# A change to a kernel

A Trainium2 kernel in raw Bass. Each change is traced through the code before it is run; then its result is given, and at the end why.

## The inputs

From the reference program:

~~~python
kernel_name = 'mk_perceiver_d2_seqx_r8_e2c65c'
~~~

The reference program's inputs, by name, type and shape:

~~~text
x: float32 [4, 128, 128]
ctx_1024: float32 [4, 2048, 128]
L0_xattn_Wq: float32 [128, 128]
L0_xattn_bq: float32 [128]
L0_xattn_Wk: float32 [128, 128]
L0_xattn_bk: float32 [128]
L0_xattn_Wv: float32 [128, 128]
L0_xattn_bv: float32 [128]
L0_xattn_Wo: float32 [128, 128]
L0_xattn_bo: float32 [128]
L0_attn_W_in: float32 [128, 512]
L0_attn_conv_w: float32 [256, 1, 4]
L0_attn_conv_b: float32 [256]
L0_attn_W_x: float32 [256, 40]
L0_attn_W_dt: float32 [8, 256]
L0_attn_b_dt: float32 [256]
L0_attn_A_log: float32 [256, 16]
L0_attn_D: float32 [256]
L0_attn_W_out: float32 [256, 128]
L0_ffn_w_gate: float32 [512, 128]
L0_ffn_w_up: float32 [512, 128]
L0_ffn_w_down: float32 [128, 512]
L1_xattn_Wg: float32 [128, 128]
L1_xattn_bg: float32 [128]
L1_xattn_Wo: float32 [128, 128]
L1_xattn_bo: float32 [128]
L1_attn_w_qkv: float32 [384, 128]
L1_attn_w_proj: float32 [128, 128]
L1_attn_b_proj: float32 [128]
L1_attn_rel_bias_table: float32 [32, 16]
L1_ffn_W1: float32 [512, 128]
L1_ffn_b1: float32 [512]
L1_ffn_W2: float32 [128, 512]
L1_ffn_b2: float32 [128]
~~~

## The kernel

This version passes the check below. Parts that the changes do not touch are left out, as marked.

~~~python
from contextlib import ExitStack
import concourse.bass as bass
from concourse import mybir
ALU = mybir.AluOpType
ACT = mybir.ActivationFunctionType
F32 = mybir.dt.float32
BF16 = mybir.dt.bfloat16
AX = mybir.AxisListType.X
P = 128
NB = 4
D = 128
T = NB * P
NH, HD = 16, 8
HG = 4
NG = NH // HG
KEYS = 2048
NC = KEYS // P
DH = 2
NS = 16
DTR = 8
CONV = 4
INNER = 512
IC = INNER // P
NDA = 4
# ... lines 25 to 33 left out
EARLY = [("x", T), ("ident", P), ("wqT", D), ("wkT", D), ("wvT", D)]
COLS = [("bq", 1), ("bk", 1), ("bv", 1), ("head_mask", HG), ("conv_b", DH), ("b_dt", DH), ("d_skip", DH),
        ("a_log", DH * NS), ("b1", IC), ("bg", 1), ("one_hot", BC), ("woT", D), ("head_rows", D)]
LATE = [("w_in", 4 * P), ("w_x", DH * DBC), ("w_dt", DH * P), ("w_out", DH * D), ("w_gateT", INNER),
        ("w_upT", INNER), ("w_downT", INNER), ("w1T", INNER), ("w2T", INNER), ("wgT", D), ("wo1", D),
        ("wqkvT", 3 * D), ("w_projT", D), ("bias_table", NH), ("bias_hot", 2 * P)]
ROWS = ["bo0", "bo1", "b_proj", "b2"]
LAG = 2
INVERSE, INVERSE_T, VALUES, SCALE, PROJECT, ADD, RSTD, NORM, TURN = 6, 7, 8, 9, 10, 11, 11, 12, 13
def due(t, stage):
    b = (t - stage) // NG
    return b if (t - stage) % NG == 0 and 0 <= b < NB else None
STEPS = NG * (NB - 1) + TURN + 1, 4 * NB
# ... lines 47 to 56 stand in the diff
        out[name] = (at, at + width)
        at += width
    return out, at
def two_layers(nc, early, cols, late, rows, ctx_T, taps, ctx, out):
    st = ExitStack()
    with st:
        def sb(name, shape, dt=F32):
            return st.enter_context(nc.sbuf_tensor(name, shape, dt))
# ... lines 65 to 75 left out
        def C(name, i=0, n=1):
            return cols_sb[:, co[name][0] + i:co[name][0] + i + n]
        def L(name):
            return late_sb[:, la[name][0]:la[name][1]]
        def row(name):
            return rows_sb[:, ROWS.index(name), :]
        ident = E("ident")
# ... lines 83 to 113 left out
        def turn(branch, shape, dt=F32, at=None):
# ... lines 115 to 118 left out
            at = used.get(branch, 0) if at is None else at
            used[branch] = at + words
            assert used[branch] <= REGION, (branch, used[branch])
            flat = region[:, at:at + words]
# ... lines 123 to 129 left out
        wz = turn("heads", [2, HG, NG, HG, HD], at=used["ssm"])
# ... lines 131 to 137 left out
        w_tap = turn("ssm", [CONV, DH * P])
        xn_pad = turn("ssm", [NB, CONV - 1 + P])
        used["ssm"] = loop_at + 4 * T
        sp = turn("ssm", [DH, 3, T])
        bc_rest = turn("ssm", [T])
        dt_low = turn("ssm", [T])
        state = turn("ssm", [3, T], at=loop_at)
        c_sb = turn("ssm", [2, T])
        read = turn("ssm", [3, T])
        skip = turn("skip", [DH, P], at=loop_at + 12 * T)
        y2 = turn("ssm", [DH, T])
# ... lines 149 to 154 stand in the diff
        w_tmp = sb("w_tmp", [P, INNER])
        q_heads = turn("heads", [HG, T], at=8960)
        probs_T = turn("heads", [2 * NG, HG, P])
        w_names = ["w_gateT", "w_upT", "w_downT", "w1T", "w2T"]
        wq = [sb(f"wq_{n}", [P, INNER], BF16) for n in w_names]
        w_pair = sb("w_pair", [2, 1])
        w_diag = sb("w_diag", [2, 2])
        q_abs = sb("q_abs", [P, NB])
        q_step = sb("q_step", [P, NB])
        q_inv = sb("q_inv", [P, NB])
        q_mul = sb("q_mul", [P, NB])
# ... lines 166 to 206 left out
        bank = [st.enter_context(nc.psum_tensor(f"bank{i}", [P, 512], F32)) for i in range(8)]
# ... lines 208 to 216 left out
            return bank[2 if v == 2 * NB - 1 else 7]
        def turned_xn(n, b):
            at = bank[[7 - b % 2 * 4, 6 if b else 7, 5 + b % 2, 7 if b == 3 else b][n]]
            return at[:, 3 * P:4 * P] if n == 1 else at[:, b * P:b * P + P]
        def turned_xq(b):
            return bank[0 if b % 2 else 7][:, 0:P // 2].bitcast(BF16)
        def kv_bank(v, i):
# ... lines 224 to 230 stand in the diff
            bc_hi bc_parts dt_sb dt_ps sp_abs sp_exp dt_base delta delta_rest du du_rest read_last skip a_neg pads k_pads b_ps c_ps c_sb
            decay drive drive_pe b_tok_ps b_tok duT duT_sb du_B state read y y2 out_ps q_mul q_rnd h_mul h_rnd xq q_gate xqT xqT_sb gate_ps up_ps silu
            hid hq hqT hqT_sb down g_ps g_sb g_scores c_gate_ps c_gate row_max shift p2 p2T p2T_sb mix mix_sb
            fin ext ext_ps ext_row rng z_inv z_out xnT_all xq8 hid_ps hid_sb h_round h_clip h_q h_q_last down8""".split()
        S = {n: sem("s_" + n) for n in names}
        ctx_T_in = [sem(f"s_ctx_T_in{b}") for b in range(NB)]
        ctx_T_rest_in = sem("s_ctx_T_rest_in")
        ctx_in = [sem(f"s_ctx_in{b}") for b in range(NB)]
        def done(ins, name):
            return ins.then_inc(S[name], 1)
        block = st.enter_context(nc.Block())
        @block.sync
        def _(sp_):
            sp_.dma_start(early_sb[:, :], early).then_inc(S["early_in"], 16)
            for half, here in ((slice(0, NC // 2), ctx_T_in[0]), (slice(NC // 2, NC), ctx_T_rest_in)):
                sp_.dma_start(ctx_T_sb[:, 0, half, :], ctx_T[0][:, half, :]).then_inc(here, 16)
            sp_.dma_start(cols_sb[:, :], cols).then_inc(S["cols_in"], 16)
            for b in range(1, NB):
                sp_.dma_start(ctx_T_sb[:, b, :, :], ctx_T[b]).then_inc(ctx_T_in[b], 16)
            sp_.dma_start(rows_sb[:, :, :].rearrange("p r d -> p (r d)"),
# ... lines 251 to 256 stand in the diff
            sp_.wait_ge(S["state"], 2)
            skewed = bass.AP(bias_dram, 0, [[P * (REL + 2), NH], [REL + 2, P], [1, REL]])
            sp_.dma_start(skewed, bias_vec[:, None, 0:REL].to_broadcast([NH, P, REL])).then_inc(S["bias_out"], 16)
            sp_.wait_ge(S["bias_out"], 16)
            sp_.wait_ge(S["x_ready"], 3 * NB)
            by_query = bass.AP(bias_dram, P - 1, [[REL + 1, P], [P * (REL + 2), NH], [1, P]])
            sp_.dma_start(rel_bias[:, :, :], by_query).then_inc(S["bias_in"], 16)
            for b in (0, 2):
                sp_.wait_ge(S["x_ready"], 5 * NB + b + 1)
                sp_.dma_start(out[b], X[6][:, b, :]).then_inc(S["stored"], 16)
            sp_.wait_ge(S["stored"], 16 * NB)
        @block.gpsimd
        def _(pool):
# ... lines 270 to 274 left out
            done(pool.memset(ones[:, :], 1.0), "ones_set")
            link(pool.memset(wz[:, :, :, :, :, :].rearrange("p i j g k d -> p (i j g k d)"), 0.0))
            done(pool.memset(v_heads[:, :, :, :, :, :].rearrange("p b j g k d -> p (b j g k d)"), 0.0), "pads")
            done(pool.memset(xn_pad[:, :, 0:CONV - 1], 0.0), "pads")
            done(pool.memset(decay[:, :, 0:T:P], 0.0), "pads")
            pool.wait_ge(S["early_in"], 16)
            for i, name in enumerate(("wkT", "wvT")):
# ... lines 282 to 284 left out
            def add_bias(i, name):
                pool.wait_ge(S["rows_in"], 16)
                if i:
                    pool.wait_ge(S["x_ready"], NB * i)
                else:
                    pool.wait_ge(S["early_in"], 16)
                done(pool.tensor_tensor(xb[:, :, :], X[i], row(name)[:, None, :].to_broadcast([P, NB, D]), ALU.add),
                     "xb_ready")
            add_bias(0, "bo0")
            pool.wait_ge(S["late_in"], 16)
            pool.wait_ge(S["taps_in"], 16)
            for j in range(CONV):
                done(pool.tensor_tensor(w_tap[:, j, :], L("w_in")[:, 0:DH * P], w_tap[:, j, :], ALU.mult), "w_tap")
            pool.wait_ge(S["w_scaled"], 1)
            def quantise_weight(i):
# ... lines 300 to 302 left out
                link(pool.tensor_scalar(w_tmp[:, :], L(w_names[i]), w_inv[:, i:i + 1], ROUND, ALU.mult, ALU.add))
                link(pool.tensor_scalar(w_tmp[:, :], w_tmp[:, :], ROUND + top_q, ROUND - top_q, ALU.min, ALU.max))
                done(pool.tensor_scalar(wq[i][:, :], w_tmp[:, :], -ROUND, 1.0, ALU.add, ALU.mult), "w_quant")
# ... lines 306 to 309 left out
            done(pool.tensor_tensor(delta[:, 1, :], du[:, 1, :], sp[:, 1, 1, :], ALU.add), "delta_rest")
            pool.wait_ge(S["delta_rest"], 1)
            pool.wait_ge(S["u"], DH * len(SSM_GROUPS))
            done(pool.tensor_tensor(du[:, 1, :], delta[:, 1, :], u[:, 1, :], ALU.mult), "du_rest")
            for k in range(NS * DH - 1):
# ... lines 315 to 319 left out
                done(pool.tensor_tensor(read[:, k % 3, :], state[:, k % 3, :], c_sb[:, n % 2, :], ALU.mult), "read")
# ... lines 321 to 326 left out
        def _(act):
            steps = [0]
            def link(ins):
                done(ins, "act_step")
                steps[0] += 1
                act.wait_ge(S["act_step"], steps[0])
            def rsqrt_var(i, b):
                act.wait_ge(S["ln_mv"], NB * i + b + 1)
                link(act.activation(lnv[:, b:b + 1], mv[:, b, 1:2], ACT.Ln, bias=eps_col[:, :]))
                done(act.activation(rstd[:, b:b + 1], lnv[:, b:b + 1], ACT.Exp, scale=-0.5), "ln_rstd")
            def copy_xn_T(n, b):
                act.wait_ge(S["xnT"], NB * n + b + 1)
                dst = xn_pad[:, b, CONV - 1:] if n == 1 else xn_T[:, b * P:b * P + P]
                if n == 1:
                    act.wait_ge(S["pads"], 2)
                done(act.activation(dst, turned_xn(n, b), ACT.Copy), "xnT_sb")
            def keys(v):
                act.wait_ge(S["kv_ps"], 2 * v + 2 if v else 1)
                act.wait_ge(S["k_pads"], 1)
                for g in range(NG):
                    rows = slice(32 * g, 32 * g + 32)
                    ins = act.activation(k_groups[rows, g, v * P:v * P + P], bank[6][rows, 0:P], ACT.Identity,
                                         bias=C("bk")[rows, :])
                    if v == 0 and g < NG - 1:
                        done(ins, "k_first")
                done(ins, "k_sb")
            def values(v):
                act.wait_ge(S["kv_ps"], 2 * v + 2)
                done(act.activation(v_T[:, :], kv_bank(v, 1)[:, P:2 * P], ACT.Identity, bias=C("bv")), "vT_sb")
# ... lines 356 to 364 stand in the diff
            def gates(i):
                b0, b1, _, (gate_bank, at) = SSM_GROUPS[i]
                n = (b1 - b0) * P
                act.wait_ge(S["gates_ps"], i + 1)
                done(act.activation(gate[:, :, b0 * P:b1 * P],
                                    bank[gate_bank][:, at:at + DH * n].rearrange("p (h t) -> p h t", h=DH),
                                    ACT.Silu), "gate_sb")
            def heads_out(v):
                act.wait_ge(S["pv"], v + 1)
                if v >= 1:
                    act.wait_ge(S["attn"], v)
                done(act.activation(o_T[:, :], bank[5][:, 0:P], ACT.Copy), "o_sb")
            def self_keys(b):
                act.wait_ge(S["kv_ps"], 2 * NB + 1 + b // (NB - 1))
                for g in range(NG):
                    rows = slice(32 * g, 32 * g + 32)
                    ins = act.activation(k_groups[rows, g, b * P:b * P + P], bank[6][rows, b * P:b * P + P], ACT.Copy)
                done(ins, "k_sb")
            def attention(ph):
                for t in range(STEPS[ph]):
                    if ph == 0 and t % NG == 3 and t // NG + 1 < NB:
                        keys(t // NG + 1)
                    if t < 4 * NB:
# ... lines 388 to 394 left out
                        src = bank[t % 3][:, :].rearrange("p (h k) -> p h k", h=HG) if ph == 0 else neg_biased[:, t % 3]
                        for j in range(HG):
                            h = HG * g + j
                            ins = act.activation(probs[:, w % 4, j, :], src[:, j, :], ACT.Exp,
                                                 bias=neg_max[:, w % 4, j:j + 1], scale=1.0 if ph == 0 else -1.0,
# ... lines 400 to 418 left out
            act.wait_ge(S["early_in"], 16)
            act.wait_ge(S["eps_set"], 1)
# ... lines 421 to 426 left out
            act.wait_ge(S["cols_in"], 16)
# ... lines 428 to 430 left out
            done(act.activation(one_hot_b[:, :], C("one_hot", 0, BC), ACT.Copy), "consts")
            done(act.activation(ident_b[:, :], ident, ACT.Copy), "consts")
            done(act.activation(ident_255[:, :], ident[0:2 * IC, 0:2 * IC], ACT.Copy, scale=INV255), "consts")
            a_rates = a_neg[:, :, :].rearrange("p a n -> p (a n)")
            link(act.activation(a_rates, C("a_log", 0, DH * NS), ACT.Exp))
            done(act.activation(a_rates, a_rates, ACT.Copy, scale=-1.0), "a_neg")
            attention(0)
# ... lines 438 to 445 stand in the diff
            act.wait_ge(S["dbc_ps"], 1)
            done(act.activation(dt_low[96:96 + DTR, :], bank[6][96:96 + DTR, :], ACT.Copy), "dt_sb")
            done(act.activation(bc_parts[:, :], bank[6][0:3 * BC, :], ACT.Copy), "bc_hi")
            act.preload_act_table_set("natural_log_exp_and_others")
            for hf in range(DH):
                act.wait_ge(S["dt_ps"], hf + 1)
                done(act.activation(sp[:, hf, 0, :], bank[4 + hf][:, :], ACT.Abs, bias=C("b_dt", hf)), "sp_abs")
            for hf in range(DH):
                act.wait_ge(S["sp_abs"], hf + 1)
                link(act.activation(sp[:, hf, 2, :], sp[:, hf, 0, :], ACT.Exp, scale=-1.0))
                done(act.activation(sp[:, hf, 1, :], sp[:, hf, 2, :], ACT.Ln, bias=1.0), "sp_exp")
# ... lines 457 to 477 left out
            for k in range(NS * DH):
# ... lines 479 to 485 left out
                dst = decay[:, k % NDA, :].rearrange("p (b t) -> p b t", b=NB)[:, :, 1:]
                src = delta[:, hf, :].rearrange("p (b t) -> p b t", b=NB)[:, :, 1:]
                done(act.activation(dst, src, ACT.Exp, scale=a_neg[:, hf, n:n + 1]), "decay")
# ... lines 489 to 500 left out
            for b in range(NB):
                act.wait_ge(S["q_mul"], b // 2 + 1)
                done(act.activation(q_rnd[:, b, :], xn[:, b, :], ACT.Identity, scale=q_mul[:, b:b + 1],
                                    bias=round_col[:, :]), "q_rnd")
# ... lines 505 to 507 left out
            def silu(b):
                act.wait_ge(S["q_gate"], 1)
                act.wait_ge(S["gate_ps"], b + 1)
                done(act.activation(sw[:, b, :], bank[1 + b % 2][:, :], ACT.Silu, scale=q_gate[:, b:b + 1]), "silu")
            def round_hidden(b):
                act.wait_ge(S["h_mul"], b // 2 + 1)
                done(act.activation(h_rnd[:, b, :], hid[:, b, :], ACT.Identity, scale=h_mul[:, b:b + 1],
                                    bias=round_col[:, :]), "h_rnd")
# ... lines 516 to 557 left out
            for b in range(NB):
                act.wait_ge(S["shift"], b + 1)
                for g in range(4):
# ... lines 561 to 564 left out
                    done(act.activation(p2[:, b % 2, g, :], bank[g][:, :], ACT.Exp, bias=shift[:, b:b + 1],
# ... lines 566 to 583 left out
            for c in range(IC):
                act.wait_ge(S["hid_ps"], c + 1)
                done(act.activation(h_T[:, c, :], bank[c][:, :], ACT.Gelu, scale=zs[:, 0, 5:6],
                                    bias=C("b1", c)), "hid_sb")
            act.wait_ge(S["z_inv"], 2)
            for c in range(IC - 1):
                done(act.activation(h_r1[:, c, :], h_T[:, c, :], ACT.Identity, scale=zs[:, 1, 1:2], bias=round_col[:, :]),
                     "h_round")
            act.wait_ge(S["h_clip"], 1)
            done(act.activation(h_q[:, IC - 1, :], h_r2[:, IC - 1, :], ACT.Identity, bias=neg_round[:, :]), "h_q_last")
            for b in (1, 3):
                act.wait_ge(S["x_ready"], 5 * NB + b + 1)
                act.dma_start(out[b], X[6][:, b, :]).then_inc(S["stored"], 16)
        @block.vector
        def _(dve):
            steps = [0]
            def link(ins):
                done(ins, "dve_step")
                steps[0] += 1
                dve.wait_ge(S["dve_step"], steps[0])
            def mark(ins):
                done(ins, "dve_step")
                steps[0] += 1
                return steps[0]
            def after(step):
                dve.wait_ge(S["dve_step"], step)
# ... lines 610 to 614 left out
            def normed(i, b):
                dve.wait_ge(S["ln_rstd"], NB * i + b + 1)
                done(dve.tensor_scalar(xn[:, b, :], X[i][:, b, :], mv[:, b, 0:1], rstd[:, b:b + 1],
                                       ALU.subtract, ALU.mult), "xn")
            def place_values(b, src):
                src = src.rearrange("p (g j d) -> p g j d", g=NG, j=HG)
                for j in range(HG):
                    ins = dve.tensor_copy(v_heads[:, b, j, :, j, :], src[:, :, j, :])
                return ins
            def keys_values(v):
                dve.wait_ge(S["v_tok_ps"], v + 1)
                done(place_values(v, v_tok_at(v)), "v_sb")
            def reduce_weight(i):
                dve.wait_ge(S["late_in"], 16)
                done(dve.tensor_reduce(w_red[:, i:i + 1], L(w_names[i]), AX, ALU.add if i < 3 else ALU.max,
                                       apply_absolute_value=True), "w_red")
            def weight_sums():
                dve.wait_ge(S["bias_vec"], 1)
                done(dve.tensor_copy(bias_vec[:, :], bank[6][0:NH, 2 * P:4 * P]), "bias_sb")
                link(dve.tensor_reduce(w_pair[:, :], bank[6][0:2, P:2 * P], AX, ALU.max))
                link(dve.tensor_scalar(w_scale[:, 0:3], bank[6][:, 0:3], 1.0 / (INNER * D), 1e-5, ALU.mult, ALU.max))
                done(dve.tensor_scalar(w_diag[:, :], ident[0:2, 0:2], w_pair[:, 0:1], None, ALU.mult), "w_diag")
            def weight_inverses():
                dve.wait_ge(S["w_all"], 1)
                link(dve.tensor_scalar(w_scale[:, 3:5], bank[6][:, 8:10], INV127, 1e-8, ALU.mult, ALU.max))
                done(dve.reciprocal(w_inv[:, :], w_scale[:, :]), "w_scaled")
            def queries(ph, b):
                dve.wait_ge(S["q_ps"], (2 if b else 1) if ph == 0 else 3 + b // (NB - 1))
                dve.wait_ge(S["cols_in"], 16)
                cols = slice(b * P, b * P + P)
                for j in range(HG):
                    if ph == 0:
                        ins = dve.tensor_scalar(q_heads[:, j, cols], bank[5][:, cols], C("bq"), C("head_mask", j),
                                                ALU.add, ALU.mult)
                    else:
                        ins = dve.tensor_scalar(q_heads[:, j, cols], bank[5][:, cols], C("head_mask", j), None,
                                                ALU.mult)
# ... lines 652 to 658 left out
            def scaled(v):
# ... lines 660 to 663 left out
                done(dve.tensor_tensor(attn_T[:, v % 2, :], o_T[:, :], sums_bank(v)[:, P:2 * P], ALU.mult), "attn")
# ... lines 665 to 668 left out
                done(dve.reciprocal(inv_sum[:, v % 2, :], row_sum[:, v % 2, :]), "inv_sum")
            def inverse_turned(v):
                dve.wait_ge(S["invT_ps"], v + 1)
                if v >= 1:
                    dve.wait_ge(S["spread_ps"], v)
                done(dve.tensor_copy(inv_T[:, :], sums_bank(v)[0:NH, 0:P]), "invT_sb")
            def token_extremes(b):
# ... lines 676 to 681 stand in the diff
                    if t < 4 * NB:
                        w = ph * 16 + t
                        b, g = t // NG, t % NG
                        if ph == 0 and t == 3:
                            dve.wait_ge(S["pads"], 1)
                            keys_values(0)
                        dve.wait_ge(S["scores"], w + 1)
                        src = bank[t % 3][:, :].rearrange("p (h k) -> p h k", h=HG)
                        if ph == 0:
                            if w >= 4:
                                dve.wait_ge(S["probs"], w - 3)
                            done(dve.tensor_reduce(neg_max[:, w % 4, :], src, AX, ALU.max, negate=True), "neg_max")
                        else:
                            dve.wait_ge(S["bias_in"], 16)
                            dve.wait_ge(S["probs"], w - 2)
                            for j in range(HG):
                                ins = dve.tensor_tensor_reduce(neg_biased[:, t % 3, j, :], src[:, j, :],
                                                               rel_bias[:, HG * g + j, :], -1.0, HIGHEST,
                                                               ALU.add, ALU.min, neg_max[:, w % 4, j:j + 1])
# ... lines 701 to 713 left out
                    if due(t, ADD) is not None:
# ... lines 715 to 718 left out
                        done(dve.tensor_tensor(X[i_out][:, b, :], bank[5][:, 2 * P:3 * P], xb[:, b, :], ALU.add),
# ... lines 720 to 727 left out
                    if due(t, INVERSE_T) is not None:
                        inverse_turned(ph * NB + due(t, INVERSE_T))
                    if ph == 0 and t % NG == 0 and 0 < t // NG < NB:
                        keys_values(t // NG)
                    if ph == 0 and WEIGHTS <= t < WEIGHTS + 5:
                        reduce_weight(t - WEIGHTS)
                    if ph == 0 and t == WEIGHTS + 5:
# ... lines 735 to 740 stand in the diff
                dve.wait_ge(S["ext_ps"], 2 * i + 2)
                link(dve.tensor_reduce(rng[:, i, :], bank[7][:, 256:256 + 2 * IC].rearrange("p (m c) -> p m c", m=2),
                                       AX, ALU.max))
            def affine_step(i):
                z = zs[:, i, :]
                link(dve.tensor_scalar(z[:, 0:1], rng[:, i, 0:1], rng[:, i, 1:2], 1e-8, ALU.add, ALU.max))
                done(dve.reciprocal(z[:, 1:2], z[:, 0:1]), "z_inv")
                dve.wait_ge(S["z_inv"], i + 1)
            def affine_bounds(i, w):
                z = zs[:, i, :]
                at = mark(dve.tensor_scalar(z[:, 7:8], rng[:, i, 1:2], z[:, 1:2], 255.0, ALU.mult, ALU.mult))
                done(dve.tensor_tensor(z[:, 5:6], z[:, 0:1], w_scale[:, w:w + 1], ALU.mult), "z_out")
                after(at)
                link(dve.tensor_scalar(z[:, 2:3], z[:, 7:8], ROUND, ROUND, ALU.add, ALU.max))
                link(dve.tensor_scalar(z[:, 6:7], z[:, 2:3], ROUND + 255.0, -1.0, ALU.min, ALU.mult))
                mark(dve.tensor_scalar(z[:, 3:4], z[:, 6:7], 2.0 * ROUND, None, ALU.add))
                link(dve.tensor_scalar(z[:, 4:5], z[:, 6:7], 2.0 * ROUND, 255.0, ALU.add, ALU.add))
            done(dve.memset(eps_col[:, :], EPS), "eps_set")
# ... lines 759 to 761 left out
            dve.wait_ge(S["early_in"], 16)
# ... lines 763 to 777 left out
            for hf in range(DH):
                dve.wait_ge(S["sp_abs"], hf + 1)
                ins = dve.tensor_scalar(du[:, hf, :], bank[4 + hf][:, :], C("b_dt", hf), 0.0, ALU.add, ALU.max)
# ... lines 781 to 783 left out
            done(dve.tensor_tensor(delta[:, 0, :], du[:, 0, :], sp[:, 0, 1, :], ALU.add), "delta")
            dve.wait_ge(S["delta"], 1)
            dve.wait_ge(S["u"], DH * (len(SSM_GROUPS) - 1) + 1)
            done(dve.tensor_tensor(du[:, 0, :], delta[:, 0, :], u[:, 0, :], ALU.mult), "du")
            def drive(k):
# ... lines 789 to 794 left out
                done(dve.tensor_tensor(bank[3 + k % 3][:, :], du[:, hf, :], bank[spread_bank(n)][:, :], ALU.mult), "drive")
            dve.wait_ge(S["du"], 1)
            drive(0)
            for k in range(NS * DH):
# ... lines 799 to 811 left out
                done(dve.tensor_tensor_scan(state[:, k % 3, :], decay[:, k % NDA, :], bank[3 + k % 3][:, :], 0.0,
                                            ALU.mult, ALU.add), "state")
# ... lines 814 to 817 left out
            done(dve.tensor_tensor(read[:, last % 3, :], state[:, last % 3, :], c_sb[:, (NS - 1) % 2, :], ALU.mult),
                 "read_last")
            dve.wait_ge(S["gate_sb"], len(SSM_GROUPS))
            for hf in range(DH):
                dve.wait_ge(S["y"], DH * (NS - 1) + hf + 1)
                done(dve.tensor_tensor(y2[:, hf, :], bank[6 + hf][:, :], gate[:, hf, :], ALU.mult), "y2")
            for b in range(NB):
                dve.wait_ge(S["out_ps"], b + 1)
                done(dve.tensor_tensor(X[2][:, b, :], bank[b][:, 0:P], X[1][:, b, :], ALU.add), "x_ready")
                moments(2, b)
            def token_steps(src, size, step, inv, mul, pair, ready, between=()):
                cols = slice(2 * pair, 2 * pair + 2)
                between = list(between) + [None] * 3
                at = mark(dve.tensor_reduce(size[:, cols], src[:, cols, :], AX, ALU.max, apply_absolute_value=True))
                if between[0]:
                    between[0]()
                after(at)
                at = mark(dve.tensor_scalar(step[:, cols], size[:, cols], 1e-5, None, ALU.max))
                if between[1]:
                    between[1]()
                after(at)
                at = mark(dve.reciprocal(inv[:, cols], step[:, cols]))
                if between[2]:
                    between[2]()
                after(at)
                done(dve.tensor_scalar(mul[:, cols], inv[:, cols], 127.0, None, ALU.mult), ready)
# ... lines 844 to 851 left out
            done(dve.tensor_scalar(q_gate[:, :], q_step[:, :], w_scale[:, 0:1], INV127, ALU.mult, ALU.mult), "q_gate")
            link(dve.tensor_scalar(q_up[:, :], q_step[:, :], w_scale[:, 1:2], INV127, ALU.mult, ALU.mult))
            for b in range(NB):
                dve.wait_ge(S["q_rnd"], b + 1)
                done(dve.tensor_scalar(xq[:, b, :], q_rnd[:, b, :], -ROUND, None, ALU.add), "xq")
            def hidden(b):
                dve.wait_ge(S["silu"], b + 1)
                dve.wait_ge(S["up_ps"], b + 1)
                done(dve.scalar_tensor_tensor(hid[:, b, :], bank[3 + b % 2][:, :], q_up[:, b:b + 1], sw[:, b, :],
                                              ALU.mult, ALU.mult), "hid")
            def rounded(b):
                dve.wait_ge(S["h_rnd"], b + 1)
                done(dve.tensor_scalar(hq[:, b, :], h_rnd[:, b, :], -ROUND, None, ALU.add), "hq")
# ... lines 865 to 871 left out
            link(dve.tensor_scalar(h_out[:, :], h_step[:, :], w_scale[:, 2:3], INV127, ALU.mult, ALU.mult))
            rounded(2)
            rounded(3)
            for b in range(NB):
                dve.wait_ge(S["down"], b + 1)
                done(dve.scalar_tensor_tensor(X[3][:, b, :], bank[7 if b % 2 else 0][:, 0:D], h_out[:, b:b + 1],
                                              X[2][:, b, :], ALU.mult, ALU.add), "x_ready")
# ... lines 879 to 885 left out
            def shifts(b):
                dve.wait_ge(S["row_max"], 4 * b + 4)
                link(dve.tensor_reduce(top[:, b:b + 1], row_max[:, b, :], AX, ALU.max))
                link(dve.tensor_tensor(top_c[:, b:b + 1], top[:, b:b + 1], c_gate[:, b:b + 1], ALU.add))
                done(dve.tensor_tensor(shift[:, b:b + 1], c_gate[:, b:b + 1], top_c[:, b:b + 1], ALU.subtract), "shift")
            def finish_gated(b):
                dve.wait_ge(S["p2"], 4 * b + 4)
                link(dve.tensor_reduce(sums[:, b:b + 1], part_sum[:, b, :], AX, ALU.add))
# ... lines 894 to 896 left out
                done(dve.scalar_tensor_tensor(X[4][:, b, :], bank[7][:, 128 + (b % 2) * P:256 + (b % 2) * P],
                                              inv[:, b:b + 1], xb[:, b, :], ALU.mult, ALU.add), "x_ready")
# ... lines 899 to 929 left out
            def late_normed(b):
                dve.wait_ge(S["ln_rstd"], 5 * NB + b + 1)
                done(dve.tensor_scalar(xn[:, b, :], late_proj(b), mv[:, b, 0:1], rstd[:, b:b + 1],
                                       ALU.subtract, ALU.mult), "xn")
# ... lines 934 to 950 left out
            rounded_at = mark(dve.tensor_scalar(t1, bank[6][:, :], zs[:, 0, 1:2], ROUND, ALU.mult, ALU.add))
            affine_bounds(0, 3)
            after(rounded_at)
            link(dve.tensor_scalar(t2, t1, zs[:, 0, 3:4], zs[:, 0, 4:5], ALU.max, ALU.min))
            done(dve.tensor_scalar(xq_T[:, :], t2, -ROUND, None, ALU.add), "xq8")
# ... lines 956 to 963 left out
            rounded_at = mark(dve.tensor_scalar(h_r1[:, last, :], h_T[:, last, :], zs[:, 1, 1:2], ROUND,
                                                ALU.mult, ALU.add))
            affine_bounds(1, 4)
            def clip(c):
                if c == last:
                    after(rounded_at)
# ... lines 970 to 972 left out
                return done(ins, "h_clip") if c == last else mark(ins)
            def quantised(c):
                done(dve.tensor_scalar(h_q[:, c, :], h_r2[:, c, :], -ROUND, None, ALU.add), "h_q")
            first_at = clip(0)
            clip(last)
            after(first_at)
            quantised(0)
            for c in (1, 2):
                after(clip(c))
# ... lines 982 to 984 left out
            for b in range(NB):
                dve.wait_ge(S["down8"], b + 1)
                done(dve.scalar_tensor_tensor(X[6][:, b, :], bank[3 + b][:, 0:D], zs[:, 1, 5:6], xb[:, b, :],
                                              ALU.mult, ALU.add), "x_ready")
        @block.tensor
        def _(pe):
            def mm(dst, lhsT, rhs, start=True, stop=True):
                return pe.matmul(dst, lhsT, rhs, start=start, stop=stop)
            def turn_xn(i, n, b):
# ... lines 994 to 1006 left out
                done(pe.transpose(turned_xn(n, b), xn[:, b, :], ident), "xnT")
            def keep_warm(n, at):
                for _ in range(n):
                    mm(bank[at][:, 0:2 * P], ones[:, :].bitcast(BF16)[:, 0:P], ones[:, :].bitcast(BF16))
            def keys_values(v, i):
# ... lines 1012 to 1015 left out
                for j in range(HG):
                    pe.wait_ge(ctx_T_rest_in if v == 0 and j >= HG // 2 else ctx_T_in[v], 16)
                    for g in range(NG):
                        ins = mm(kv_bank(v, i)[32 * g:32 * g + 32, i * P:i * P + P],
# ... lines 1020 to 1022 left out
            def turn_values(v):
                pe.wait_ge(S["k_sb"], v + 1)
                pe.wait_ge(S["vT_sb"], v + 1)
                done(pe.transpose(v_tok_at(v), v_T[:, :], ident), "v_tok_ps")
            def weight_sums():
                pe.wait_ge(S["v_sb"], NB)
                pe.wait_ge(S["late_in"], 16)
                pe.wait_ge(S["ones_set"], 1)
                pe.wait_ge(S["w_red"], 5)
                mm(bank[6][:, 0:3], ones[:, :], w_red[:, 0:3])
                pe.transpose(bank[6][0:2, P:2 * P], w_red[:, 3:5], ident)
                done(mm(bank[6][0:NH, 2 * P:4 * P], L("bias_table")[0:NBUCKET, :], L("bias_hot")[0:NBUCKET, :]), "bias_vec")
            def spread_maxima():
                pe.wait_ge(S["w_diag"], 1)
                done(mm(bank[6][:, 8:10], ones[0:2, :], w_diag[:, :]), "w_all")
            def channels(i, part):
# ... lines 1039 to 1044 stand in the diff
                                 L("w_in")[:, (DH + hf) * P:(DH + hf + 1) * P], xn_pad[:, b0:b1, CONV - 1:])
                    done(ins, "gates_ps")
                    return
                pe.wait_ge(S["w_tap"], CONV)
                conv_bank, col = conv_at[part]
                for j in range(CONV):
                    ins = mm(bank[conv_bank][:, col:col + n], w_tap[:, j, part * P:part * P + P],
                             xn_pad[:, b0:b1, j:j + P], j == 0, j == CONV - 1)
                done(ins, "conv_ps")
            def self_queries_keys(b0, b1):
                cols = slice(b0 * P, b1 * P)
                pe.wait_ge(S["xnT_sb"], 3 * NB + b1)
                if b0:
                    pe.wait_ge(S["q_heads"], NB + b0)
                    pe.wait_ge(S["k_sb"], NB + b0)
                done(mm(bank[5][:, cols], L("wqkvT")[:, 0:D], xn_T[:, cols]), "q_ps")
                done(mm(bank[6][:, cols], L("wqkvT")[:, D:2 * D], xn_T[:, cols]), "kv_ps")
            def self_values():
                pe.wait_ge(S["xnT_sb"], 4 * NB)
                for b in range(NB):
                    ins = mm(bank[7][:, b * P:b * P + P], xn_T[:, b * P:b * P + P], L("wqkvT")[:, 2 * D:3 * D])
                done(ins, "v_ps")
            def turn_probs(w):
# ... lines 1068 to 1072 left out
                for j in range(HG):
                    ins = pe.transpose(bank[3 + w % 2][:, j * P:j * P + P], probs[:, w % 4, j, :], ident)
                done(ins, "probs_T_ps")
            def turn_inverse(ph, b):
# ... lines 1077 to 1086 left out
                done(pe.transpose(sums_bank(v)[0:NH, 0:P], inv_sum[:, v % 2, :], ident), "invT_ps")
            def heads(ph, b):
# ... lines 1089 to 1096 left out
                for j in range(HG):
                    for g in range(NG):
                        ins = mm(bank[5][32 * g:32 * g + 32, 0:P],
# ... lines 1100 to 1102 left out
            def spread_inverse(ph, b):
                v = ph * NB + b
                pe.wait_ge(S["invT_sb"], v + 1)
                done(mm(sums_bank(v)[:, P:2 * P], C("head_rows", 0, D)[0:NH, :], inv_T[:, :]), "spread_ps")
            def attention(ph):
                w_o = C("woT", 0, D) if ph == 0 else L("w_projT")
                for t in range(STEPS[ph]):
                    if t < 4 * NB:
# ... lines 1111 to 1118 left out
                        for j in range(HG):
                            ins = mm(bank[t % 3][:, j * P:j * P + P],
# ... lines 1121 to 1127 left out
                    if ph == 0 and t == 1:
                        pe.wait_ge(S["xnT_sb"], NB)
                        done(mm(bank[5][:, P:T], E("wqT"), xn_T[:, P:T]), "q_ps")
# ... lines 1131 to 1145 left out
                    if ph == 0:
                        for group, part in CHANNELS.get(t, ()):
                            channels(group, part)
# ... lines 1149 to 1154 left out
                    if due(t, PROJECT) is not None:
                        v = ph * NB + due(t, PROJECT)
                        pe.wait_ge(S["attn"], v + 1)
                        done(mm(bank[5][:, 2 * P:3 * P], attn_T[:, v % 2, :], w_o), "proj")
# ... lines 1159 to 1162 left out
            pe.wait_ge(S["ones_set"], 1)
            keep_warm(FILLS["early_in"], 7)
            pe.wait_ge(S["early_in"], 16)
            pe.wait_ge(S["wz"], HG)
            turn_xn(0, 0, 0)
            turn_xn(0, 0, 1)
            pe.wait_ge(S["xnT_sb"], 1)
# ... lines 1170 to 1177 stand in the diff
                    pe.wait_ge(S["u"], DH * i + hf + 1)
                    ins = mm(bank[6][0:DBC, cols], L("w_x")[:, hf * DBC:(hf + 1) * DBC], u[:, hf, cols],
                             hf == 0, hf == DH - 1)
            done(ins, "dbc_ps")
            pe.wait_ge(S["dt_sb"], 1)
            for hf in range(DH):
                done(mm(bank[4 + hf][:, :], L("w_dt")[96:96 + DTR, hf * P:hf * P + P], dt_low[96:96 + DTR, :]), "dt_ps")
            keep_warm(FILLS["bc_parts"], 7)
            pe.wait_ge(S["bc_parts"], 2)
            pe.wait_ge(S["consts"], 2)
            def spread_b(n):
# ... lines 1189 to 1192 left out
                else:
                    pe.wait_ge(S["gate_sb"], len(SSM_GROUPS))
                if n not in BY_PE:
                    done(mm(bank[spread_bank(n)][:, :], one_hot_b[0:3 * BC, n:n + 1].to_broadcast([3 * BC, P]),
                            bc_parts[:, :]), "b_ps")
            def spread_c(n):
                if n >= 1:
                    pe.wait_ge(S["c_sb"], n)
                done(mm(bank[2][:, :], one_hot_b[0:3 * BC, NS + n:NS + n + 1].to_broadcast([3 * BC, P]),
                        bc_parts[:, :]), "c_ps")
            def tokens_of_b():
                pe.wait_ge(S["dt_base"], 1)
                for b in range(NB):
                    for hf in range(DH):
                        ins = mm(bank[5][:, b * NS:b * NS + NS], u[:, hf, b * P:b * P + P],
                                 L("w_x")[:, hf * DBC:hf * DBC + NS], hf == 0, hf == DH - 1)
                done(ins, "b_tok_ps")
            def turn_du(hf):
# ... lines 1211 to 1214 left out
                for b in range(NB):
                    ins = pe.transpose(bank[1][:, b * P:b * P + P], du[:, hf, b * P:b * P + P], ident)
                done(ins, "duT")
            def drive(k):
# ... lines 1219 to 1221 left out
                for b in range(NB):
                    ins = pe.transpose(bank[3 + k % 3][:, b * P:b * P + P], du_B[:, b, hf, :], ident)
# ... lines 1224 to 1230 left out
            for hf in range(DH):
                mm(bank[6 + hf][:, :], skip[:, hf, :], u[:, hf, :], True, False)
            for k in range(NS * DH):
# ... lines 1234 to 1248 left out
                done(mm(bank[6 + hf][:, :], ident, read[:, k % 3, :], False, n == NS - 1), "y")
            for hf in range(DH):
                pe.wait_ge(S["y2"], hf + 1)
                for b in range(NB):
                    ins = mm(bank[b][:, 0:P], y2[:, hf, b * P:b * P + P],
                             L("w_out")[:, hf * D:hf * D + D], hf == 0, hf == DH - 1)
# ... lines 1255 to 1261 left out
            def gate_up(b):
# ... lines 1263 to 1266 left out
                done(mm(bank[1 + b % 2][:, :], xq_T[:, b * P:b * P + P], wq[0][:, :]), "gate_ps")
                if b >= 2:
                    pe.wait_ge(S["hid"], b - 1)
                done(mm(bank[3 + b % 2][:, :], xq_T[:, b * P:b * P + P], wq[1][:, :]), "up_ps")
# ... lines 1271 to 1278 left out
            def down(b):
# ... lines 1280 to 1283 left out
                for c in range(IC):
                    ins = mm(bank[7 if b % 2 else 0][:, 0:D], hq_T[:, b, c, :], wq[2][:, c * P:c * P + P],
# ... lines 1286 to 1306 left out
            def gated_queries(b):
# ... lines 1308 to 1310 left out
                done(mm(bank[4 + b % 2][:, b * P:b * P + P], L("wgT"), xn_T[:, b * P:b * P + P]), "g_ps")
            def gated_scores(b, g):
                if b >= 1:
                    pe.wait_ge(S["p2"], 4 * (b - 1) + g + 1)
                done(mm(bank[g][:, :], g_T[:, b * P:b * P + P],
                        ctx_T_sb[:, b, 4 * g:4 * g + 4, :].rearrange("p c k -> p (c k)")), "g_scores")
            def mix(b, g):
# ... lines 1318 to 1322 left out
                for c in range(4):
                    ins = mm(bank[6][:, (b % 2) * P:(b % 2) * P + P], ctx_sb[:, b, HG * c + g, :], p2_T[:, w % 4, c, :],
                             g == 0 and c == 0, g == 3 and c == 3)
                done(ins, "mix")
            def project_mix(b):
# ... lines 1328 to 1332 left out
                done(mm(bank[7][:, 128 + (b % 2) * P:256 + (b % 2) * P], mix_T[:, b % 2, :], L("wo1")), "fin")
# ... lines 1334 to 1343 left out
            for b in range(NB):
                ins = mm(bank[7][:, b:b + 1], xn_T[:, b * P:b * P + P], C("bg"))
# ... lines 1346 to 1349 left out
            for b in range(NB):
                for g in range(4):
# ... lines 1352 to 1355 left out
                    for c in range(4):
                        ins = pe.transpose(bank[4 + w % 2][:, c * P:c * P + P], p2[:, b % 2, g, c * P:c * P + P], ident)
# ... lines 1358 to 1371 left out
            def late_project(b):
# ... lines 1373 to 1375 left out
                mm(late_proj(b), ident, xb[:, b, :], True, False)
                pe.wait_ge(S["attn"], v + 1)
                done(mm(late_proj(b), attn_T[:, v % 2, :], L("w_projT"), False, True), "proj")
            def turn_last_xn(b):
                pe.wait_ge(S["xn"], 5 * NB + b + 1)
                ins = pe.transpose(bank[6][:, b * P:b * P + P], xn[:, b, :], ident)
                if b == NB - 1:
                    done(ins, "xnT_all")
            def extremes(i):
                pe.wait_ge(S["ext"], NB + i)
                done(pe.transpose(bank[7][0:2 * IC, 384:512], ext[:, i, :, :].rearrange("p m c -> p (m c)"), ident),
                     "ext_ps")
                pe.wait_ge(S["ext_row"], i + 1)
                done(mm(bank[7][:, 256:256 + 2 * IC], ext_row[:, i:i + 1].to_broadcast([2 * IC, P]), ident_255[:, :]),
# ... lines 1390 to 1401 left out
            pe.wait_ge(S["consts"], 3)
# ... lines 1403 to 1406 left out
            for c in range(IC):
                done(mm(bank[c][:, :], wq[3][:, c * P:c * P + P], xq_T[:, :]), "hid_ps")
            extremes(1)
            for i, c in enumerate((0, 1, IC - 1, 2)):
# ... lines 1411 to 1414 left out
                for b in range(NB):
                    ins = mm(bank[3 + b][:, 0:D], h_q[:, c, b * P:b * P + P], wq[4][:, c * P:c * P + P],
# ... lines 1417 to 1431 left out
def packed(inputs):
    import numpy as np
    a = {k: np.asarray(v) for k, v in inputs.items()}
    def rows_of(m, at=0):
        out = np.zeros((P, m.shape[1]), np.float32)
        out[at:at + m.shape[0]] = m
# ... lines 1438 to 1440 left out
    def col(v):
# ... lines 1442 to 1453 left out
    early = {"x": a["x"].transpose(1, 0, 2).reshape(P, T), "ident": np.eye(P, dtype=np.float32),
             "wqT": a["L0_xattn_Wq"].T, "wkT": a["L0_xattn_Wk"].T, "wvT": a["L0_xattn_Wv"].T}
    cols = {"bq": col(a["L0_xattn_bq"]), "bk": col(a["L0_xattn_bk"]), "bv": col(a["L0_xattn_bv"]), "head_mask": head_mask,
            "conv_b": col(a["L0_attn_conv_b"]),
            "b_dt": col(a["L0_attn_b_dt"]), "d_skip": col(a["L0_attn_D"]), "a_log": by_chunk(a["L0_attn_A_log"]),
            "b1": col(a["L1_ffn_b1"]), "bg": col(a["L1_xattn_bg"]), "one_hot": one_hot,
            "woT": a["L0_xattn_Wo"].T, "head_rows": head_rows}
    late = {"w_in": a["L0_attn_W_in"], "w_x": by_chunk(w_x), "w_dt": rows_of(a["L0_attn_W_dt"], 96),
# ... lines 1462 to 1467 left out
    return {
        "early": np.ascontiguousarray(np.concatenate([early[n] for n, _ in EARLY], 1)),
        "cols": np.ascontiguousarray(np.concatenate([cols[n] for n, _ in COLS], 1)),
        "late": np.ascontiguousarray(np.concatenate([late[n] for n, _ in LATE], 1)),
        "rows": np.ascontiguousarray(np.concatenate(rows)),
        "ctx_T": np.ascontiguousarray(context.reshape(NB, P, NG, HG, D).transpose(0, 4, 3, 2, 1).reshape(NB, D, NC, P)),
        "taps": np.ascontiguousarray(a["L0_attn_conv_w"].reshape(DH * P, CONV).T.reshape(-1)),
        "ctx": np.ascontiguousarray(context),
    }
def kernel(**inputs):
    import concourse.bacc as bacc
    from concourse.bass_utils import run_bass_kernel_spmd
    arrays = packed(inputs)
# ... lines 1481 to 1486 left out
~~~

## The check

Each version is built for the chip and then run in the instruction-level simulator with its race detector on. The run must end, and the outputs must be finite and agree with the reference within bounds. A version can fail by a data race, a semaphore race, a deadlock, NaN or inf, wrong values, a read of memory that it has not written, or a refusal by the build. The simulator fills memory that was never written with NaN and refuses most reads of bytes that still belong to an earlier tile.

## Change 1, to the kernel above

~~~diff
--- before.py
+++ after.py
@@ -47,10 +47,12 @@
 BY_PE = tuple(range(5, NS, 2))
 WEIGHTS = 9
 LAST_TURN, LAST_QK = 2, 6
-CHANNELS = {17: [(0, 0)], 18: [(0, 1)], 23: [(0, "gates"), (1, "gates")], 25: [(1, 0), (1, 1)]}
+CHANNELS = {18: [(0, "inputs")], 20: [(0, "gates")], 22: [(1, "inputs")]}
+CONVOLVE = {18: (0, 3), 19: (0, 1), 22: (1, 3), 23: (1, 1)}
 FILLS = {"early_in": 20, "bc_parts": 16, "hidden": 12, "hidden_rest": 12, "swiglu_out": 4}
-SSM_GROUPS = [(0, 2, [(0, 0), (0, 2 * P)], (1, 0)), (2, 3, [(2, 0), (2, P)], (2, 2 * P)),
+SSM_GROUPS = [(0, 2, [(0, 0), (0, 2 * P)], (1, 0)), (2, 3, [(2, 0), (2, P)], (4, 2 * P)),
               (3, 4, [(3, 0), (5, 0)], (4, 0))]
+LAST_GROUP = len(SSM_GROUPS) - 1
 def places(fields):
     at, out = 0, {}
     for name, width in fields:
@@ -149,6 +151,7 @@
         du_T = turn("ssm", [NB, DH, P])
         du_B = turn("ssm", [NB, DH, P])
         b_tok = sb("b_tok", [P, NB, NS])
+        tap_cols = sb("tap_cols", [P, DH, CONV])
         w_red = sb("w_red", [P, 5])
         w_scale = sb("w_scale", [P, 5])
         w_inv = sb("w_inv", [P, 5])
@@ -224,7 +227,7 @@
             return bank[4 if v == 0 and i == 1 else 6]
         def v_tok_at(v):
             return bank[6 if v else 4][:, 2 * P:3 * P]
-        names = """taps_in early_in cols_in late_in rows_in bias_out bias_in stored consts ones_set eps_set act_step dve_step
+        names = """taps_in tap_cols_in xi_ps conv_sb early_in cols_in late_in rows_in bias_out bias_in stored consts ones_set eps_set act_step dve_step
             pool_step w_red w_diag w_all w_scaled w_quant bias_vec bias_sb ln_mv ln_rstd xn xnT xnT_sb x_ready
             xb_ready q_ps q_heads wz kv_ps k_first k_sb vT_sb v_tok_ps v_ps v_sb scores neg_max probs probs_T_ps
             probs_T_sb pv inv_sum invT_ps invT_sb spread_ps o_sb attn proj gates_ps conv_ps w_tap u gate_sb dbc_ps
@@ -251,6 +254,8 @@
                           rows.partition_broadcast(P)).then_inc(S["rows_in"], 16)
             sp_.dma_start(late_sb[:, :], late).then_inc(S["late_in"], 16)
             sp_.dma_start(w_tap[:, :, :].rearrange("p j c -> p (j c)"), taps.partition_broadcast(P)).then_inc(S["taps_in"], 16)
+            by_channel = bass.AP(taps.tensor, 0, [[1, P], [P, DH], [DH * P, CONV]])
+            sp_.dma_start(tap_cols[:, :, :], by_channel).then_inc(S["tap_cols_in"], 16)
             for b in range(NB):
                 sp_.dma_start(ctx_sb[:, b, :, :], ctx[b].rearrange("(p r) d -> p r d", r=NC)).then_inc(ctx_in[b], 16)
             sp_.wait_ge(S["bias_sb"], 1)
@@ -356,9 +361,15 @@
             def channel_inputs(i):
                 b0, b1, conv_at, _ = SSM_GROUPS[i]
                 n = (b1 - b0) * P
+                if i < LAST_GROUP:
+                    act.wait_ge(S["conv_sb"], i + 1)
+                    for hf in range(DH):
+                        cols = slice(b0 * P, b1 * P)
+                        done(act.activation(u[:, hf, cols], u[:, hf, cols], ACT.Silu, bias=C("conv_b", hf)), "u")
+                    return
                 for hf in range(DH):
                     shared = conv_at[0][0] == conv_at[1][0]
-                    act.wait_ge(S["conv_ps"], DH * i + (DH if shared else hf + 1))
+                    act.wait_ge(S["conv_ps"], DH if shared else hf + 1)
                     at, col = conv_at[hf]
                     done(act.activation(u[:, hf, b0 * P:b1 * P], bank[at][:, col:col + n], ACT.Silu,
                                         bias=C("conv_b", hf)), "u")
@@ -438,8 +449,8 @@
             channel_inputs(0)
             channel_inputs(1)
             gates(0)
+            channel_inputs(2)
             gates(1)
-            channel_inputs(2)
             gates(2)
             for hf in range(DH):
                 done(act.activation(skip[:, hf, :], ident, ACT.Copy, scale=C("d_skip", hf)), "skip")
@@ -676,6 +687,29 @@
                 dve.wait_ge(S["xn"], 5 * NB + b + 1)
                 dve.tensor_reduce(ext[:, 0, 0, b:b + 1], xn[:, b, :], AX, ALU.max)
                 done(dve.tensor_reduce(ext[:, 0, 1, b:b + 1], xn[:, b, :], AX, ALU.min, negate=True), "ext")
+            conv_at_step = {}
+            def convolve(i, first):
+                b0, b1, conv_at, _ = SSM_GROUPS[i]
+                n = (b1 - b0) * P
+                if first == CONV - 1:
+                    dve.wait_ge(S["tap_cols_in"], 16)
+                    dve.wait_ge(S["xi_ps"], i + 1)
+                for j in (first, first - 1):
+                    lag = CONV - 1 - j
+                    for hf in range(DH):
+                        at, col = conv_at[hf]
+                        src = bank[at][:, col:col + n].rearrange("p (b t) -> p b t", b=b1 - b0)
+                        dst = u[:, hf, b0 * P:b1 * P].rearrange("p (b t) -> p b t", b=b1 - b0)
+                        if lag:
+                            after(conv_at_step[hf])
+                            ins = dve.scalar_tensor_tensor(dst[:, :, lag:], src[:, :, 0:P - lag], tap_cols[:, hf, j:j + 1],
+                                                           dst[:, :, lag:], ALU.mult, ALU.add)
+                        else:
+                            ins = dve.tensor_scalar(dst, src, tap_cols[:, hf, j:j + 1], None, ALU.mult)
+                        if j == 0 and hf == DH - 1:
+                            done(ins, "conv_sb")
+                        else:
+                            conv_at_step[hf] = mark(ins)
             def attention(ph):
                 i_out = 1 if ph == 0 else 5
                 for t in range(STEPS[ph]):
@@ -735,6 +769,8 @@
                         weight_sums()
                     if ph == 0 and t == WEIGHTS + 6:
                         weight_inverses()
+                    if ph == 0 and t in CONVOLVE:
+                        convolve(*CONVOLVE[t])
             def range_of_all(i):
                 dve.wait_ge(S["ext_ps"], 2 * i + 1)
                 done(dve.tensor_reduce(ext_row[:, i:i + 1], bank[7][0:2 * IC, 384:512], AX, ALU.max), "ext_row")
@@ -1039,6 +1075,11 @@
                 b0, b1, conv_at, (gate_bank, at) = SSM_GROUPS[i]
                 n = (b1 - b0) * P
                 pe.wait_ge(S["xnT_sb"], NB + b1)
+                if part == "inputs":
+                    for hf, (at, col) in enumerate(conv_at):
+                        ins = mm(bank[at][:, col:col + n], L("w_in")[:, hf * P:hf * P + P], xn_pad[:, b0:b1, CONV - 1:])
+                    done(ins, "xi_ps")
+                    return
                 if part == "gates":
                     for hf in range(DH):
                         ins = mm(bank[gate_bank][:, at + hf * n:at + hf * n + n],
@@ -1170,8 +1211,8 @@
             done(mm(bank[5][:, 0:P], E("wqT"), xn_T[:, 0:P]), "q_ps")
             keys_values(0, 0)
             attention(0)
-            for part in (0, 1, "gates"):
-                channels(2, part)
+            for group, part in ((2, 0), (2, 1), (1, "gates"), (2, "gates")):
+                channels(group, part)
             for i, (b0, b1, _, _) in enumerate(SSM_GROUPS):
                 cols = slice(b0 * P, b1 * P)
                 for hf in range(DH):
~~~

### Trace

1. The hunks in order.
   - Constants: `CHANNELS` now runs (0,"inputs") at t=18, (0,"gates") at 20, (1,"inputs") at 22. `CONVOLVE` is new. Group 1's gates move from bank 2 cols 256:512 to bank 4 cols 256:512. `LAST_GROUP` = 2.
   - SBUF: `tap_cols` [128, 2, 4] fp32, 32 bytes per partition.
   - Semaphores: `tap_cols_in`, `xi_ps`, `conv_sb`.
   - Sync: one DMA of `by_channel` into `tap_cols`.
   - ACT `channel_inputs`: groups 0 and 1 apply Silu in place on `u`; group 2 waits a smaller `conv_ps` count.
   - ACT order: `channel_inputs(2)` now precedes `gates(1)`.
   - DVE: `convolve` reads banks 0 and 2 and writes `u`; it is called at the end of steps 18, 19, 22, 23.
   - PE `channels`: an "inputs" part with one matmul per half.
   - PE after attention(0): (2,0), (2,1), (1,"gates"), (2,"gates").

2. Tap layout. `packed` flattens `reshape(DH * P, CONV).T`, so tap j of channel c is element j*256+c. `[[1, P], [P, DH], [DH * P, CONV]]` reads p + 128*hf + 256*j into `tap_cols[p, hf, j]`, and the largest index is 127+128+768 = 1023, the last element. The innermost source step is 256 elements, so the Trainium skill's DMA page makes it one descriptor per element: slow, but 1024 elements is far below 65,535 per engine. DVE waits `tap_cols_in` 16 before its first use. The values and the fence hold.

3. Arithmetic. The old path used `xn_pad[:, b0:b1, j:j + P]`, so token t got x[t+j-3]. The new path has lag = 3-j: j=3 writes all of `dst`; j=2, 1, 0 add `src[:, :, 0:P - lag]` into `dst[:, :, lag:]`. The first lag tokens of each block get no term, which equals the zero pad. Projection is linear, so both forms agree. Bias and Silu follow on ACT. No value fault.

4. Does the DVE chain order its read-modify-writes? Group 0, t=18: j=3 marks steps s+1 (hf 0) and s+2 (hf 1); j=2 hf 0 does `after(s+1)`, marks s+3; hf 1 does `after(s+2)`, marks s+4. At t=19, j=1 waits s+3 and s+4, and j=0 waits j=1's marks. The last instruction increments `conv_sb` to 1; group 1 brings it to 2 at t=23. ACT waits i+1 = 1, then 2. The hf 0 j=0 result precedes the signalling instruction on a queue the Trainium skill's PSUM page calls strict FIFO, and the signal is attached to an engine instruction. Group 1's first operation has lag 0 and needs no earlier mark, so the dictionary entry left at hf 1 is harmless.

5. Operand legality. `scalar_tensor_tensor` has one PSUM tensor, one SBUF tensor and a [P,1] pointer scalar, all fp32 at partition 0. The PSUM page's limit of one PSUM tensor input is kept. The matmul outputs are 256 and 128 columns inside single banks: bank 0 at 0:256 and 256:512, bank 2 at 0:128 and 128:256.

6. Can DVE and PE wait on each other? Block 1 is normalised at t=16 and turned at 17, so `xnT_sb` 6 is reachable before PE's t=18. Block 2 is normalised at t=20 and turned at 21, so `xnT_sb` 7 precedes t=22. `convolve` is at the end of DVE's step, and PE's PROJECT at t=18 (b=2) uses `attn` 3 from SCALE at t=17. Lines 1131 to 1145 are left out, but the stage constants give PE no need for a DVE step later than its own. No cycle appears.

7. Are banks 0 and 2 free at t=18 and t=22? Scores 15 sat in bank 0 and scores 14 in bank 2. Turning probs 15 falls at t=17 with LAG 2 and needs the Exp output, which follows the `neg_max` reduction of that bank. Later rewrites come in the SSM phase, behind `bc_parts` and `gate_sb`, which follow ACT's `channel_inputs` and therefore `conv_sb`. These close.

8. Who has `w_in` in place? PE's `weight_sums` waits `late_in` 16. DVE's `weight_sums` at t=14 waits its `bias_vec`, and DVE's later `neg_max` values feed the probs that PE turns by t=17. PE must have passed `late_in` by then.

9. `u` is now written at t=18 rather than after attention. Its declaration is among omitted lines, so an alias with heads tiles cannot be settled. If it shares with `wz`, PE's key/value matmuls have ended, since `v_sb` NB is waited before t=18. No fault is shown.

10. Group 2 on `conv_ps`. Only two increments remain: (2,0) gives 1 and (2,1) gives 2. `act.wait_ge(S["conv_ps"], DH if shared else hf + 1)` with banks 3 and 5 waits 1, then 2. PE writes bank 5 while ACT reads bank 3; the banks are distinct. `u` still counts group 0, 1, 2, so the `dbc` waits match.

11. Gates in bank 4. The counts are: (0,"gates") makes `gates_ps` 1, (1,"gates") makes 2, (2,"gates") makes 3. Group 1 has n = 128, so it fills bank 4 cols 256:512; group 2 fills bank 4 cols 0:256. PE issues (1,"gates") and then (2,"gates") with only `pe.wait_ge(S["xnT_sb"], NB + b1)` = 8 between, already met by (2,0).

12. Can ACT read bank 4 while PE writes it? `gates(1)` does `act.wait_ge(S["gates_ps"], i + 1)`, which is 2, then reads `bank[gate_bank][:, at:at + DH * n]`, bank 4 cols 256:512 on all partitions. That value is posted when (1,"gates") completes, just as PE goes on to (2,"gates") in the same bank and the same quadrants. ACT does not wait for 3 first; only `gates(2)` does, afterwards. PE does not wait `gate_sb` before (2,"gates").

13. Does the new ACT order close it? `channel_inputs(2)` before `gates(1)` waits `conv_ps` 2, posted before either gate matmul, so it orders nothing against (2,"gates"). It can only delay ACT by luck of timing. The old layout was safe: group 1's gates were alone with its conv parts in bank 2, and ACT had waited for those shared parts before `gates(1)`. The Trainium skill's PSUM page says a TensorE write and a ScalarE read in one bank and quadrant collide even at disjoint columns.

14. Remaining places. The `dt_ps` writes to banks 4 and 5 follow `dt_sb`, which ACT issues after `gates(2)`, so they are ordered. Bank 1 holds only group 0's gates. `skip` is untouched.

15. Weighing: arithmetic, counts, taps and the DVE chain close. What stays open is the unordered pair on bank 4, PE writing group 2's gates against ACT reading group 1's. No semaphore separates them on any schedule, though the actual overlap depends on timing. The forecast is a race reported as a PSUM bank conflict; the residual chance of passing is that disjoint columns go unreported.

Verdict before the run: it fails with a data race (chance of passing: 20 in 100).

### Result

The version was refused by the build.

~~~text
ValueError: Your last dimension for taps ap.ap=[[1, 128], [128, 2], [256, 4]] isn't contiguous! This results in O(n) DMAs for 1 element each. Fix or silence with `dma_start(..., allow_slow_non_contiguous=True)` or `with nc.allow_non_contiguous_dma(reason=...)`, which add [1, 1] padding
  line 1525, in kernel: two_layers(nc, *args, out)
  line 245, in two_layers: @block.sync
  line 258, in _: sp_.dma_start(tap_cols[:, :, :], by_channel).then_inc(S["tap_cols_in"], 16)
~~~

## Trying a fix

The message refuses the DMA into `tap_cols`. Its pattern `[[1, 128], [128, 2], [256, 4]]` is `by_channel`: partitions, halves, taps. The last dimension steps 256 elements, because `packed` flattens `reshape(DH * P, CONV).T`, so the four taps of one channel lie 256 apart and each moves alone: 128 * 2 * 4 = 1024 single-element runs. The change added that DMA; the build rejects it without an opt-in. A repair has to supply the same [P, DH, CONV] values from contiguous rows. Reordering `taps` itself would break the broadcast load of `w_tap`, which group 2 still needs. The host can place the eight values per partition in `cols`, already loaded under `cols_in`. The separate tile, DMA and semaphore then go. No other printed DMA of the change has this slip.

~~~diff
--- before.py
+++ after.py
@@ -34,5 +34,6 @@
 EARLY = [("x", T), ("ident", P), ("wqT", D), ("wkT", D), ("wvT", D)]
 COLS = [("bq", 1), ("bk", 1), ("bv", 1), ("head_mask", HG), ("conv_b", DH), ("b_dt", DH), ("d_skip", DH),
-        ("a_log", DH * NS), ("b1", IC), ("bg", 1), ("one_hot", BC), ("woT", D), ("head_rows", D)]
+        ("a_log", DH * NS), ("b1", IC), ("bg", 1), ("one_hot", BC), ("woT", D), ("head_rows", D),
+        ("tap_cols", DH * CONV)]
 LATE = [("w_in", 4 * P), ("w_x", DH * DBC), ("w_dt", DH * P), ("w_out", DH * D), ("w_gateT", INNER),
         ("w_upT", INNER), ("w_downT", INNER), ("w1T", INNER), ("w2T", INNER), ("wgT", D), ("wo1", D),
@@ -152,5 +153,4 @@
         du_B = turn("ssm", [NB, DH, P])
         b_tok = sb("b_tok", [P, NB, NS])
-        tap_cols = sb("tap_cols", [P, DH, CONV])
         w_red = sb("w_red", [P, 5])
         w_scale = sb("w_scale", [P, 5])
@@ -228,5 +228,5 @@
         def v_tok_at(v):
             return bank[6 if v else 4][:, 2 * P:3 * P]
-        names = """taps_in tap_cols_in xi_ps conv_sb early_in cols_in late_in rows_in bias_out bias_in stored consts ones_set eps_set act_step dve_step
+        names = """taps_in xi_ps conv_sb early_in cols_in late_in rows_in bias_out bias_in stored consts ones_set eps_set act_step dve_step
             pool_step w_red w_diag w_all w_scaled w_quant bias_vec bias_sb ln_mv ln_rstd xn xnT xnT_sb x_ready
             xb_ready q_ps q_heads wz kv_ps k_first k_sb vT_sb v_tok_ps v_ps v_sb scores neg_max probs probs_T_ps
@@ -255,6 +255,4 @@
             sp_.dma_start(late_sb[:, :], late).then_inc(S["late_in"], 16)
             sp_.dma_start(w_tap[:, :, :].rearrange("p j c -> p (j c)"), taps.partition_broadcast(P)).then_inc(S["taps_in"], 16)
-            by_channel = bass.AP(taps.tensor, 0, [[1, P], [P, DH], [DH * P, CONV]])
-            sp_.dma_start(tap_cols[:, :, :], by_channel).then_inc(S["tap_cols_in"], 16)
             for b in range(NB):
                 sp_.dma_start(ctx_sb[:, b, :, :], ctx[b].rearrange("(p r) d -> p r d", r=NC)).then_inc(ctx_in[b], 16)
@@ -693,5 +691,5 @@
                 n = (b1 - b0) * P
                 if first == CONV - 1:
-                    dve.wait_ge(S["tap_cols_in"], 16)
+                    dve.wait_ge(S["cols_in"], 16)
                     dve.wait_ge(S["xi_ps"], i + 1)
                 for j in (first, first - 1):
@@ -703,8 +701,8 @@
                         if lag:
                             after(conv_at_step[hf])
-                            ins = dve.scalar_tensor_tensor(dst[:, :, lag:], src[:, :, 0:P - lag], tap_cols[:, hf, j:j + 1],
+                            ins = dve.scalar_tensor_tensor(dst[:, :, lag:], src[:, :, 0:P - lag], C("tap_cols", hf * CONV + j),
                                                            dst[:, :, lag:], ALU.mult, ALU.add)
                         else:
-                            ins = dve.tensor_scalar(dst, src, tap_cols[:, hf, j:j + 1], None, ALU.mult)
+                            ins = dve.tensor_scalar(dst, src, C("tap_cols", hf * CONV + j), None, ALU.mult)
                         if j == 0 and hf == DH - 1:
                             done(ins, "conv_sb")
@@ -1499,5 +1497,6 @@
             "b_dt": col(a["L0_attn_b_dt"]), "d_skip": col(a["L0_attn_D"]), "a_log": by_chunk(a["L0_attn_A_log"]),
             "b1": col(a["L1_ffn_b1"]), "bg": col(a["L1_xattn_bg"]), "one_hot": one_hot,
-            "woT": a["L0_xattn_Wo"].T, "head_rows": head_rows}
+            "woT": a["L0_xattn_Wo"].T, "head_rows": head_rows,
+            "tap_cols": a["L0_attn_conv_w"].reshape(DH, P, CONV).transpose(1, 0, 2).reshape(P, DH * CONV)}
     late = {"w_in": a["L0_attn_W_in"], "w_x": by_chunk(w_x), "w_dt": rows_of(a["L0_attn_W_dt"], 96),
             "w_out": by_chunk(a["L0_attn_W_out"]), "w_gateT": a["L0_ffn_w_gate"].T, "w_upT": a["L0_ffn_w_up"].T,
~~~

The refused DMA is gone. Column `hf * CONV + j` holds tap j of channel 128 * hf + p, and `cols_in` guards it. `cols` widens by 8 words per partition, the 32 bytes that `tap_cols` took, so space is even if the left-out shapes follow `COLS`. The refusal hid the bank 4 pair of steps 12 and 13: PE writes group 2's gates while ACT reads group 1's. This patch leaves that pair alone, so a race report is the likelier end. Chance of passing: 22 in 100.

The patched version failed with a data race.

~~~text
PsumBankConflict: PSUM bank conflict (core 0): Activation READ(bank4) and the earlier PE WRITE(bank4) both use PSUM bank 4, partitions 0-31, and nothing orders them: the earlier instruction is PE instruction #388 and engine Activation is only synchronized with PE instructions through #386. Two engines may not access one 2048-byte PSUM bank within the same 32-partition quadrant at the same time, reads included and whether or not their bytes overlap (here partitions 0-127 on PE and 0-127 on Activation): the bank is one single-ported RAM per partition and the hardware does not arbitrate. On trn2 the NEFF runs to completion and NRT reports TRAINIUM_NC_ERROR_TYPE_PSUM_COLLISION (NRT_EXEC_COMPLETED_WITH_ERR, code 1004), a colliding read can return corrupted data and a colliding Activation or DVE write is mostly dropped; measured for every pairing of a PE write, an Activation read or write and a DVE read or write in one block, clean across quadrants and across banks. Order the two with a semaphore wait, or put them on different banks. (neuron-cc's scheduler fences such pairs, in a pass conc
~~~

### A second try, on top of the first

The first fault is gone: this version builds and runs, and the pair it hid now shows, as steps 12 and 13 predicted. PE instruction #388 wrote bank 4; Activation reads bank 4 and is synchronized only through #386. By the code, #386 is likely the second matmul of (1,"gates"), which raises `gates_ps` to 2, and #387 and #388 the two of (2,"gates"). `gates(1)` waits for 2 and reads columns 256:512, while PE writes 0:256 with no wait in between. The change set this off by moving group 1's gates to `(4, 2 * P)`. The repair has to hold PE until that read has ended. `gate_sb` reaches 2 when `gates(1)` completes, so PE waits for it before group 2's gates. This keeps the chosen bank and rests on printed lines. The message is cut after the pair is described.

~~~diff
--- before.py
+++ after.py
@@ -1080,4 +1080,6 @@
                     return
                 if part == "gates":
+                    if i == LAST_GROUP:
+                        pe.wait_ge(S["gate_sb"], i)
                     for hf in range(DH):
                         ins = mm(bank[gate_bank][:, at + hf * n:at + hf * n + n],
~~~

Group 2's gate matmuls now start after ACT has finished reading group 1's half of bank 4. No cycle arises: `gates(1)` needs `gates_ps` 2 and, before it, `conv_ps` 2 and `conv_sb` 2, all posted without (2,"gates"). The third `gate_sb` increment needs `gates_ps` 3, so it is ordered after this wait. The remaining risk is a fault the run had not reached, such as `u` written early over an alias or a later bank use. Chance of passing: 80 in 100.

The patched version passed the check.

The last run confirms that the taps carried in `cols` and the wait on `gate_sb` pass together; no run tested the wait alone, and the patched version was not run on a chip. It cures both faults. It gives up the overlap of PE's last gate matmuls with ACT's `gates(1)`. "With no wait in between" is false: PE waits `xnT_sb` 8, already met. "Has to hold PE" is too strong: ACT waiting `gates_ps` 3 would also do. The first try's "A repair has to supply the same [P, DH, CONV] values from contiguous rows" is too strong as well: the message also names an explicit permission for a strided DMA, though no run shows that it alone would let this DMA through.

## Why change 1 failed

The rule that refuses this version comes from the message: in raw Bass, a DMA whose last dimension is not contiguous needs an explicit permission. The Trainium skill's DMA page gives the cost, one descriptor per element. Before the change, `taps` was loaded by `taps.partition_broadcast(P)` alone, in contiguous runs. The second fault breaks the PSUM page's rule: two engines on one bank and quadrant need an order, even at disjoint columns.

On a chip. The build refuses this version, so no program exists and nothing reaches a chip.

The trace in hindsight. Step 2 went wrong. It saw that "The innermost source step is 256 elements" and then assumed that a count "far below 65,535 per engine" made the DMA acceptable. Keeping that limit does not settle whether the builder takes the pattern. The last step of 256 and the missing permission on the call were both in print, and a refusal by the build is among the ways a version can fail.

Steps 11 to 13 traced a second fault, which the build stopped short of. The first try's run shows it as the trace had it, on bank 4, and the patched version orders the pair. Step 15 ranked it first because step 2 had passed the DMA without weighing a refusal; it named the wrong fault for this version but a real one in the code behind it.

To carry over. When a change adds a DMA, above all one with a hand-built access pattern, check that the last dimension is contiguous or that an explicit permission, on the call or around it, covers the DMA, before counting descriptors or ranking any race.
